# A change to a kernel

A Trainium2 kernel in raw Bass for eight cores. Each change is traced through the code before it is run; then its result is given, and at the end why.

## The inputs

From the reference program:

~~~python
kernel_name = 'mk_seq_preln_d1_jaxref_2048_32a997'
def setup_inputs(seed: int = 0):
    np.random.seed(seed)
    _w = jnp.asarray
    def _L0_attn_setup():
        import jax, jax.numpy as jnp
        import numpy as np
        D_MODEL = 2048
        D_INNER = 4096
        LN_EPS = 1e-05
        key = jax.random.key(seed)
        k1, k2, k3, k4 = jax.random.split(key, 4)
        B, S = (2, 4096)
        x = jax.random.normal(k1, (B, S, D_MODEL), dtype=jnp.float32)
        gamma = jnp.ones((D_MODEL,), dtype=jnp.float32)
        beta = jnp.zeros((D_MODEL,), dtype=jnp.float32)
        W_in = jax.random.normal(k2, (2 * D_INNER, D_MODEL), dtype=jnp.float32) * 0.02
        W_out = jax.random.normal(k3, (D_MODEL, D_INNER), dtype=jnp.float32) * 0.02
        dt_min, dt_max = (0.001, 0.1)
        dt = jax.random.uniform(k4, (D_INNER,), dtype=jnp.float32) * (dt_max - dt_min) + dt_min
        return {'x': x, 'gamma': gamma, 'beta': beta, 'W_in': W_in, 'W_out': W_out, 'dt': dt}
    _L0_attn_in = _L0_attn_setup()
    def _L0_ffn_setup():
        import jax, jax.numpy as jnp
        import numpy as np
        DIM = 2048
        HID = 5632
        ZERO_POINT = 128.0
        def _qlinear(x, wq, scale):
            W = (wq.astype(jnp.float32) - ZERO_POINT) * scale[:, None]
            return jnp.einsum('bsd,hd->bsh', x, W)
        key = jax.random.key(seed)
        ks = jax.random.split(key, 7)
        B, S = (4, 2048)
        sg = jax.random.uniform(ks[1], (HID,)) * (0.02 / np.sqrt(DIM)) + 0.0001
        su = jax.random.uniform(ks[3], (HID,)) * (0.02 / np.sqrt(DIM)) + 0.0001
        sd = jax.random.uniform(ks[5], (DIM,)) * (0.02 / np.sqrt(HID)) + 0.0001
        return {'x': jax.random.normal(ks[0], (B, S, DIM), dtype=jnp.float32), 'wq_gate': jax.random.randint(ks[2], (HID, DIM), 0, 256, dtype=jnp.int32), 's_gate': sg, 'wq_up': jax.random.randint(ks[4], (HID, DIM), 0, 256, dtype=jnp.int32), 's_up': su, 'wq_down': jax.random.randint(ks[6], (DIM, HID), 0, 256, dtype=jnp.int32), 's_down': sd}
    _L0_ffn_in = _L0_ffn_setup()
    _d = {
        "L0_attn_x": _L0_attn_in["x"],
        "L0_attn_gamma": _L0_attn_in["gamma"],
        "L0_attn_beta": _L0_attn_in["beta"],
        "L0_attn_W_in": _L0_attn_in["W_in"],
        "L0_attn_W_out": _L0_attn_in["W_out"],
        "L0_attn_dt": _L0_attn_in["dt"],
        "L0_ffn_wq_gate": _L0_ffn_in["wq_gate"],
        "L0_ffn_s_gate": _L0_ffn_in["s_gate"],
        "L0_ffn_wq_up": _L0_ffn_in["wq_up"],
        "L0_ffn_s_up": _L0_ffn_in["s_up"],
        "L0_ffn_wq_down": _L0_ffn_in["wq_down"],
        "L0_ffn_s_down": _L0_ffn_in["s_down"],
    }
    _x0 = _d["L0_attn_x"]
    _d["L0_attn_x"] = jax.random.normal(jax.random.fold_in(jax.random.key(seed), 1), (4, 8192, 2048), dtype=_x0.dtype)
    del _x0
    return _d
~~~

## The kernel

This version passes the check below. Parts that the changes do not touch are left out, as marked.

~~~python
import math
import numpy as np
import concourse.bass as bass
import concourse.mybir as mybir
from concourse.bass_utils import run_bass_kernel_spmd
from concourse.alu_op_type import AluOpType as OP
F32 = mybir.dt.float32
BF16 = mybir.dt.bfloat16
I32 = mybir.dt.int32
AF = mybir.ActivationFunctionType
AX = mybir.AxisListType.X
NCORES = 8
TPC = 4096
T = 1024
HT = 512
NS = TPC // T
D = 2048
ND = 16
NZ = 32
H = 5632
NH = 44
EPS = 1e-5
# ... lines 23 to 27 left out
NDP = ND // 2
MMT = 0.2155
# ... lines 30 to 34 left out
    def op(self, eng, key, fn, waits=(), lab=None, sem=None):
        self.n += 1
        self.q[eng].append((key, self.n, fn, tuple(waits), lab, sem))
# ... lines 38 to 59 left out
        for key, n, fn, waits, lab, sem in self.q[eng]:
# ... lines 61 to 75 left out
def build_program():
    nc = bass.Bass("TRN2", target_bir_lowering=False, dynamic_dma_scratch_size=4096)
    x_in = nc.dram_tensor("x", [NS, ND, 128, T], F32, kind="ExternalInput")
    xr_in = nc.dram_tensor("xr", [NS, 8, 128, D], F32, kind="ExternalInput")
    idm_in = nc.dram_tensor("idm", [128, 128], F32, kind="ExternalInput")
    out_hbm = nc.dram_tensor("out", [NS, ND, 128, T], F32, kind="ExternalOutput")
    winT = nc.dram_tensor("winT", [2 * NZ, 128, D], F32, kind="ExternalInput")
    woutT = nc.dram_tensor("woutT", [2 * ND, 128, D], F32, kind="ExternalInput")
    wqg = nc.dram_tensor("wqg", [NH, 128, D], I32, kind="ExternalInput")
    wqu = nc.dram_tensor("wqu", [NH, 128, D], I32, kind="ExternalInput")
    wqd = nc.dram_tensor("wqd", [4 * ND, 128, 11 * 128], I32, kind="ExternalInput")
    sg_in = nc.dram_tensor("sgc", [128, NH], F32, kind="ExternalInput")
    su_in = nc.dram_tensor("suc", [128, NH], F32, kind="ExternalInput")
    sd_in = nc.dram_tensor("sdc", [128, ND], F32, kind="ExternalInput")
    gc_in = nc.dram_tensor("gcc", [128, ND], F32, kind="ExternalInput")
    bc_in = nc.dram_tensor("bcc", [128, ND], F32, kind="ExternalInput")
    dtc_in = nc.dram_tensor("dtc", [128, NZ], F32, kind="ExternalInput")
    win_s = nc.dram_tensor("win_s", [2 * NZ, 128, D], BF16, kind="Internal")
    wout_s = nc.dram_tensor("wout_s", [2 * ND, 128, D], BF16, kind="Internal")
    wgu_s = nc.dram_tensor("wgu_s", [NP2, 7, 128, D], BF16, kind="Internal")
# ... lines 96 to 102 stand in the diff
    P = Plan()
    import contextlib
    with contextlib.ExitStack() as st:
        def sb(name, shape, dt):
            return st.enter_context(nc.sbuf_tensor(name, shape, dt))
        ar = sb("ar", [128, 68480], BF16)
        wb = [sb(f"wb{i}", [128, D], BF16) for i in range(NWB)]
# ... lines 110 to 116 stand in the diff
        mr = gs[3]
        ones = sb("ones", [128, 128], F32)
        m128 = sb("m128", [128, 1], F32)
        sgt = sb("sgt", [128, NH], F32)
        sut = sb("sut", [128, NH], F32)
        sdt = sb("sdt", [128, ND], F32)
        gct = sb("gct", [128, ND], F32)
        bct = sb("bct", [128, ND], F32)
        dtw = sb("dtw", [128, NZ], F32)
        sm = sb("sm", [128, 4], F32)
        idf = sb("idf", [128, 128], F32)
        cols = sb("cols", [128, 76], F32)
        pp = [st.enter_context(nc.psum_tensor(f"pp{i}", [128, T], F32)) for i in range(4)]
        xnT = ar[:, 0:ND * T]
        QB, AB, OB = ND * T, 28672, 61440
        def actv(h, lo=0, hi=T):
            return ar[:, AB + h * T + lo:AB + h * T + hi]
# ... lines 134 to 137 left out
        cm = [cols[:, 0:8], cols[:, 8:16]]
        cr = [cols[:, 16:24], cols[:, 24:32]]
        cv, cy, ct = cols[:, 32:40], cols[:, 40:48], cols[:, 48:56]
        vp = [cols[:, 56:64], cols[:, 64:72]]
        cp = cols[:, 72:76]
        xnat = [ar[:, AB + t * 4096:AB + (t + 1) * 4096].bitcast(F32) for t in range(8)]
        xnn = [x[:, :].bitcast(BF16) for x in (xs[0], xs[1], xs[2], xs[3], tb[0], tb[1], ac, r1)]
        idb = gs[3][:, 512:576].bitcast(BF16)
        dmb = [gs[3][:, 0:128], gs[3][:, 128:256]]
        bnb = gs[3][:, 256:280]
        mv = gs[3][:, 288:304]
        def xc(i, k):
            o = (k * 7 + i - 1) * HT
            return ar[:, o:o + HT]
        def xq(i):
            return tbb[:, (i - 1) * HT // 2:i * HT // 2].bitcast(BF16)
        def ax(i, j):
            o = AB + ((i - 1) * NJ + j) * HT
# ... lines 156 to 162 stand in the diff
                     + [f"xl{i}" for i in range(NXS)] + [f"xw{i}" for i in range(NXS)])
        sems = {n: st.enter_context(nc.semaphore("s_" + n)) for n in sem_names}
        P.op("pool", -1001, lambda E: E.dma_start(dtw[:, :], dtc_in[:, :]), lab="cdw", sem="cdw")
        consts = [(idf, idm_in), (gct, gc_in), (bct, bc_in), (sgt, sg_in), (sut, su_in), (sdt, sd_in)]
        for i, (t_, h_) in enumerate(consts):
            P.op("pool", -1000 + i, lambda E, t_=t_, h_=h_: E.dma_start(t_[:, :], h_[:, :]),
                 lab="cst" if i == len(consts) - 1 else None, sem="cst")
        P.op("dve", -1000, lambda E: E.memset(ones[:, :], 1.0 / D), lab="ones")
        P.op("dve", -999, lambda E: E.memset(m128[:, :], -128.0), lab="m128")
        P.op("act", -99, lambda E: E.activation(idb, idf[:, :], AF.Copy), ["cst"], "idb")
        dps = pp[0]
        P.op("dve", -54.45, lambda E: E.tensor_reduce(sm[:, 0:1], dtw[:, :], AX, OP.min), ["cdw"], "dtm0")
        P.op("pe", -54.4, lambda E: E.matmul(dps[0:1, 0:128], sm[:, 0:1], idf[:, :], start=True, stop=True), ["dtm0", "cst"], "dtrow")
        P.op("dve", -52.45, lambda E: E.tensor_reduce(sm[0:1, 2:3], dps[0:1, 0:128], AX, OP.min), ["dtrow"], "dtm1")
        P.op("pe", -52.4, lambda E: E.matmul(dps[:, 256:257], ones[0:1, :], sm[0:1, 2:3], start=True, stop=True), ["dtm1", "ones"], "dtall")
        P.op("dve", -51.4, lambda E: E.tensor_single_scalar(sm[:, 1:2], dps[:, 256:257], float(D), OP.mult), ["dtall"], "dtmin")
# ... lines 179 to 183 left out
        clock = {"t": 0.0, "u": 0}
        free = {}
# ... lines 186 to 195 left out
        def mm_unit(parts, moving, mwait):
            nk = sum(p[3] for p in parts)
            u, t0, t1 = unit(2 * nk * MMT)
            ps = pp[u % 4]
            t = t0
            done = 0
            for kind, idx, k0, n in parts:
                te = t + 2 * n * MMT
                g = slab_use({"win": win_s, "wout": wout_s}[kind][idx], D, [f"st:{kind}:{idx}"], t, te, f"su{len(slabs)}")
                for j in range(n):
                    for hf in range(2):
                        k = k0 + j
                        waits = [f"sl{g}"] if j == 0 and hf == 0 else []
                        if done == 0 and hf == 0 and u >= 4:
                            waits.append(free[u - 4])
# ... lines 211 to 213 left out
                        P.op("pe", t + (2 * j + hf) * MMT,
                             lambda E, ps=ps, hf=hf, g=g, j=j, k=k, a=done == 0, z=done == nk - 1: E.matmul(
# ... lines 216 to 224 left out
        def take_set():
# ... lines 226 to 229 left out
            return v, pp[v % 3], [free[max(u for u in free if u % 4 == v % 3)]]
        def release(u, lab):
            if phase["two"]:
                set_free[u] = [lab]
            else:
                free[u] = lab
        def pe_slot(dur):
            if phase["two"]:
                u, ps, w = take_set()
                t0 = clock["t"]
                clock["t"] = t0 + dur
            else:
# ... lines 242 to 255 stand in the diff
            P.op("act", t0 + .7, lambda E: E.activation(rows[0:n, :], ps[0:n, 0:128], AF.Copy), [f"pt{lab}"], f"pr{lab}")
            release(u, f"pr{lab}")
            P.op("pool", t0 + 1.2, lambda E: E.dma_start(dst, rows[0:n, :]), [f"pr{lab}"], f"vo{lab}", "vo")
            return t0 + 1.2
        def spread(lab, t, dst, src, sem, w):
            P.op("sp", t, lambda E: E.dma_start(dst[:, :], src.rearrange("a p -> (a p)").unsqueeze(0).broadcast_to([128, T])), w, lab, sem)
        jobs = []
        def stream(t, src, waits, use):
            jobs.append((t, len(jobs), src, waits, use))
        def place_streams():
            jobs.sort(key=lambda j: j[:2])
            freed = []
            for i, (t, _, src, waits, use) in enumerate(jobs):
                s = i % NXS
                tl = t - 25.0
                w = list(waits)
                if i >= NXS:
                    labs, tf = freed[i - NXS]
                    w += labs if isinstance(labs, list) else [labs]
                    tl = min(max(tl, tf + 0.001), t - .5)
                P.op("sp", tl, lambda E, s=s, src=src: E.dma_start(xs[s][:, :], src), w, f"x{i}", f"xl{s}")
                freed.append(use(i, s, f"x{i}", t))
        def newton(v, y, c, t, w, lab):
            yi = y.bitcast(I32)
            P.op("dve", t, lambda E: E.tensor_single_scalar(yi, v.bitcast(I32), 1, OP.logical_shift_right), w)
            P.op("dve", t + .01, lambda E: E.tensor_scalar(yi, yi, -1.0, float(MAGIC), OP.mult, OP.add))
            for i in range(3):
# ... lines 283 to 325 stand in the diff
            newton(vp[0][:, lo:hi], cy[:, lo:hi], c, t + .01, (), f"col{s}:{lo}")
            P.op("dve", later, lambda E: E.tensor_single_scalar(v, v, EPS, OP.add))
            newton(v, cr[s % 2][:, lo:hi], c, later + .01, (), None)
        def ln1_stats(s, t, dt):
            nm = cm[s % 2]
            for k in range(8):
                hold = {}
                def one(i, sl, ld, t_, k=k, hold=hold, h=0):
                    hold[h] = sl
                    c = 2 * (k % 2) + h
                    P.op("act", t_ + h * .1, lambda E: E.activation(xs[sl][:, :], xs[sl][:, :], AF.Identity, accum_out=cp[:, c:c + 1]),
                         [ld], f"ss{s}:{k}:{h}")
                    if h == 1:
                        P.op("dve", t_ + 3.0, lambda E: E.tensor_scalar(nm[:, k:k + 1], cp[:, c - 1:c], cp[:, c:c + 1], -1.0 / D,
                                                                      OP.add, OP.mult), [f"ss{s}:{k}:1"], f"nm{s}:{k}")
                        for g in range(2):
                            z = hold[g]
                            P.op("act", t_ + 6.0 + g * .1, lambda E, z=z, g=g: E.activation(
                                xs[z][:, :], xs[z][:, :], AF.Square, bias=nm[:, k:k + 1], accum_out=vp[g][:, k:k + 1]),
                                [f"nm{s}:{k}"], f"sv{s}:{k}:{g}")
                    return f"sv{s}:{k}:{h}", t_ + 6.2
                stream(t + k * dt - .001, xr_in[s, k, :, 0:T], ["T0"], one)
                stream(t + k * dt, xr_in[s, k, :, T:D], ["T0"], lambda i, sl, ld, t_, one=one: one(i, sl, ld, t_, h=1))
            t += 7 * dt + 9.0
            P.op("dve", t, lambda E: E.tensor_tensor(cv, vp[0], vp[1], OP.add), [f"sv{s}:7:1"])
            P.op("dve", t + .01, lambda E: E.tensor_single_scalar(cv, cv, 1.0 / D, OP.mult))
            ln1_columns(s, 0, 8, t + .02, (), t + 7.0)
        def ln1_gather(s, t):
            vc = tb[0][:, 0:32]
            nm, r = cm[s % 2], cr[s % 2]
# ... lines 356 to 362 stand in the diff
            def use(c):
                def f(i, sl, ld, t):
                    P.op("dve", t, lambda E: E.tensor_tensor(xs[sl][:, :], xs[sl][:, :], mu[:, :], OP.subtract), [ld, f"mu{s}"])
                    P.op("dve", t + .1, lambda E: E.tensor_tensor(xs[sl][:, :], xs[sl][:, :], r1[:, :], OP.mult), [f"r12{s}"], f"xm{s}:{c}")
                    P.op("act", t + 1, lambda E: E.activation(xnT[:, c * T:(c + 1) * T], xs[sl][:, :], AF.Identity,
                                                              scale=gct[:, c:c + 1], bias=bct[:, c:c + 1]),
                         [f"xm{s}:{c}", "cst"] + zdone, f"xn{s}:{c}")
                    return f"xn{s}:{c}", t + 1
                return f
            for c in range(ND):
                stream(t + c * dt, x_in[s, c], [], use(c))
        xp = [gs[0], gs[1]]
        xp_free = [[], []]
        def ln2_apply(s, t0, dt, zdone):
            for k in range(8):
                t = t0 + k * dt
                for i in range(2):
                    sl = i
                    c = k + 8 * i
# ... lines 382 to 388 stand in the diff
                x11, x12, x21, x22 = a[:, 0:HT], a[:, HT:T], b[:, 0:HT], b[:, HT:T]
                P.op("act", t + 2, lambda E, x=x11, k=k: E.activation(xc(2, k), x, AF.Copy), [f"xh{s}:{k}"] + zdone)
                P.op("act", t + 2.1, lambda E, x=x22, k=k: E.activation(xc(5, k), x, AF.Copy), [f"xh{s}:{k + 8}"], f"xa{s}:{k}")
                for n, (i, p, q, op_) in enumerate([(1, x11, x22, OP.add), (3, x12, x22, OP.subtract), (4, x21, x11, OP.subtract),
                                                    (6, x11, x12, OP.add), (7, x21, x22, OP.add)]):
                    P.op("dve", t + .5 + n * .01, lambda E, i=i, p=p, q=q, op_=op_, k=k: E.tensor_tensor(xc(i, k), p, q, op_),
                         zdone, f"xv{s}:{k}" if n == 4 else None)
                for i in range(2):
                    xp_free[i] = [f"xv{s}:{k}", f"xa{s}:{k}"]
        def ln2_keep(s, t0, dt):
            for k in range(8):
                t = t0 + k * dt
                hold = {}
                def first(i, sl, ld, t_, k=k, hold=hold):
                    hold["a"] = (sl, ld)
                    return [f"xv{s}:{k}", f"xa{s}:{k}"], t_ + .5 * dt
# ... lines 405 to 411 stand in the diff
                    x11, x12, x21, x22 = a[:, 0:HT], a[:, HT:T], b[:, 0:HT], b[:, HT:T]
                    kept = [f"xcw{s}:{k - 1}"] if k else []
                    P.op("act", t_ + .2 * dt, lambda E: E.activation(xq(2), x11, AF.Copy), [f"xh{s}:{k}"] + kept)
                    P.op("act", t_ + .23 * dt, lambda E: E.activation(xq(5), x22, AF.Copy), [f"xh{s}:{k + 8}"], f"xa{s}:{k}")
                    for n, (i, p, q, op_) in enumerate([(1, x11, x22, OP.add), (3, x12, x22, OP.subtract), (4, x21, x11, OP.subtract),
                                                        (6, x11, x12, OP.add), (7, x21, x22, OP.add)]):
                        P.op("dve", t_ + (.2 + n * .05) * dt, lambda E, i=i, p=p, q=q, op_=op_: E.tensor_tensor(xq(i), p, q, op_),
                             kept, f"xv{s}:{k}" if n == 4 else None)
                    P.op("pool", t_ + .5 * dt, lambda E: E.dma_start(xc_s[s, k], tbb[:, 0:7 * HT // 2].bitcast(BF16)),
                         [f"xv{s}:{k}", f"xa{s}:{k}"], f"xcw{s}:{k}", f"xv{k % 2}")
                    return [f"xv{s}:{k}", f"xa{s}:{k}"], t_ + .5 * dt
                stream(t - .001, x2_s[s, k], [f"x2w{s}:{k}"], first)
                stream(t, x2_s[s, k + 8], [f"x2w{s}:{k + 8}"], second)
        def ln2_load(s, t, dt, w):
            for k in range(8):
                P.op("sp", t + k * dt, lambda E, k=k: E.dma_start(ar[:, k * 7 * HT:(k + 1) * 7 * HT], xc_s[s, k]),
                     w + [f"xcw{s}:{k}"], f"xk{s}:{k}", f"xk{k}")
        q_freed = []
        def staging(t, src):
# ... lines 431 to 437 left out
            assert tl < t
            P.op("sp", tl, lambda E: E.dma_start(qi_f[s], src), ws, f"q{i}", f"qi{s}")
            return qi_f[s], f"q{i}"
        MS = [(0, 5), (0, 2), (1, 5), (1, 2), (0, 1), (1, 1), (0, 3), (0, 4), (1, 3), (1, 4), (0, 6), (0, 7), (1, 6), (1, 7)]
        groups = [("gu", p, g) for p in range(NP2) for g in range(2)] + [("dn", q * NDP + d, 0) for q in range(2) for d in range(NDP)]
        def stored(kind, a, g, i):
            return f"st:{kind}:{a}:{g}:{i}"
        def dst_of(kind, a, g, i):
            if kind == "gu":
# ... lines 447 to 452 stand in the diff
        def convert(j, t, dt):
            kind, a, g = groups[j]
            if kind == "gu":
                w_ = (wqg, wqu)[g]
                srcs = [w_[a, :, 0:1024], w_[a, :, 1024:2048], w_[a + NP2, :, 0:1024], w_[a + NP2, :, 1024:2048]]
                n = 1024
            else:
# ... lines 460 to 462 left out
            tiles = [qo[0], qa[0], qa[1], qo[1]]
            A = [x[:, 0:n] for x in tiles]
            name = ["c3", "c12", "c21", "c4"]
            before = {0: ["c6"], 1: ["c7"], 2: ["c6"], 3: ["c2"]}
            for m, b in enumerate([0, 3, 1, 2]):
# ... lines 468 to 498 left out
        def a_moving(k, hf):
            return actv(k, hf * HT, (hf + 1) * HT)
        clock["t"] = 0.0
        nconv = 0
        def gate_block(s, e, zu, gu):
# ... lines 504 to 506 left out
                zls, gls, tzs, tgs = (zls, zls), (gls, gls), (tzs, tzs), (tgs, tgs)
            for hf in range(2):
                zl, gl, tz, tg = zls[hf], gls[hf], tzs[hf], tgs[hf]
                i = 2 * e + hf
                n = f"{s}:{e}:{hf}"
                A, B, C = gh(3 * (i % 2)), gh(3 * (i % 2) + 1), gh(3 * (i % 2) + 2)
                pzh, pgh = pz[:, hf * HT:(hf + 1) * HT], pg[:, hf * HT:(hf + 1) * HT]
                P.op("dve", tz + .1 + hf * .1, lambda E, A=A, pzh=pzh: E.tensor_scalar(A, pzh, 15.0, -15.0, OP.min, OP.max),
# ... lines 515 to 521 stand in the diff
                    A, pzh, dtw[:, e:e + 1], A, OP.mult, OP.mult), [f"sz{n}", "dtw"], f"zt{n}")
                P.op("dve", tg + .6 + hf * .1, lambda E, B=B, C=C: E.tensor_tensor(B, B, C, OP.mult), [f"sg{n}"], f"bc{n}")
                ad = [s_out_last[s - 1]] if s > 0 else [f"nz{e // 4}"]
                P.op("dve", tg + .65 + hf * .1, lambda E, A=A, B=B, e=e, hf=hf: E.tensor_tensor(
                    actv(e, hf * HT, (hf + 1) * HT), A, B, OP.mult), ad, f"ac{n}")
            free[u_z] = f"zt{s}:{e}:1"
            free[u_g] = f"gc{s}:{e}:1"
        s_out_last = {}
        z_last = {}
        for t, at in enumerate([-60, -59, -58, -57, -56, -55, -54, -33.0]):
            P.op("sp", at, lambda E, t=t: E.dma_start(xnat[t], xr_in[0, t]), (), f"xi{t}", f"xi{t}")
        vb, vq = vp[1], cr[1]
        def stats_dve(t, at):
            for j in range(4):
                P.op("dve", at + .1 * j, lambda E, j=j: E.bn_stats(bnb[:, 6 * j:6 * j + 6], xnat[t][:, j * 512:(j + 1) * 512]), [f"xi{t}"])
# ... lines 537 to 542 left out
        def first_half(h, by_dve, t_col, t_norm, t_tr):
# ... lines 544 to 559 left out
            for c in range(ND):
                ps = pp[c % 4][:, HT:T]
# ... lines 562 to 566 left out
                dst = xnT[:, c * T + h * HT:c * T + (h + 1) * HT]
# ... lines 568 to 583 left out
        for i in range(4):
            u, _, _ = unit(0)
            d = 16 * MMT
            g = slab_use(win_s[i], D, [f"st:win:{i}"], i * d, 21.5 + (i + 1) * d, f"su{len(slabs)}")
            for hf in range(2):
                for k in range(ND):
# ... lines 590 to 595 left out
                    if k == 0:
                        w += [f"xn0:1:{12 + i}"] if hf else [f"sl{g}"]
                    last = k == ND - 1
                    P.op("pe", t, lambda E, u=u, g=g, hf=hf, k=k: E.matmul(
                        pp[u][:, hf * HT:(hf + 1) * HT], wb[g % NWB][:, k * 128:(k + 1) * 128], xnT[:, k * T + hf * HT:k * T + (hf + 1) * HT],
                        start=k == 0, stop=k == ND - 1), w, (f"su{g}" if hf else f"h0:{i}") if last else None)
            first.append((u, pp[u], (f"h0:{i}", f"su{g}"), ([21.2, 22.9, 23.6, 25.3][i], 21.5 + (i + 1) * d)))
        clock["t"] = 21.5 + 64 * MMT
        conv_at = []
        for s in range(NS):
            tz0 = clock["t"] if s else 0.0
            nxt = s + 1 < NS
            step = 2 * 32 * MMT
            if nxt:
                ln1_stats(s + 1, tz0 + 40.0, 38.0)
# ... lines 611 to 619 stand in the diff
                    continue
                if s == 0 and e == 6:
                    ln1_out(0)
                if nxt and e == 25:
                    t = ln1_out(s + 1)
# ... lines 625 to 648 stand in the diff
                u, ps, lab, t1 = mm_unit([("wout", 2 * d, 0, 16), ("wout", 2 * d + 1, 16, 16)], a_moving,
                                         lambda k: f"ac{s}:{k}:1")
                def use(d=d, ps=ps, lab=lab, s=s):
# ... lines 652 to 671 stand in the diff
                if nxt:
                    conv_at += [(to0, clock["t"], 4)]
            if s == NS - 1:
                conv_to = to0
        j = 0
        for a, b, n in conv_at:
            for i in range(n):
                convert(j, a + i * (b - a) / n, (b - a) / n)
# ... lines 680 to 686 stand in the diff
        r_free = [[last_gate] for _ in range(4)]
        r_rot = [0]
        z_free = [[free[max(u for u in free if u % 4 == 3)]] for _ in range(2)]
        u11, g12, g21, g11 = gs[2][:, 0:HT], gs[2][:, HT:T], gs[3][:, 0:HT], gs[3][:, HT:T]
        def duo(tag, nk, late, moving, mwait, slab_of):
            sets_ = [take_set() for _ in range(2)]
            X = [x[1][:, 0:HT] for x in sets_]
            Y = [x[1][:, HT:T] for x in sets_]
            Z = [pp[3][:, 0:HT], pp[3][:, HT:T]]
# ... lines 696 to 699 left out
            t = clock["t"]
# ... lines 701 to 705 left out
            for n in range(14):
                key, src, ncol, kept, off, opens, closes = slab_of(n, *MS[n])
# ... lines 708 to 716 left out
            for n, k0, k1 in runs:
# ... lines 718 to 721 left out
                sl, off = first[n, "g"]
                for k in range(k0, k1):
                    w = list(mwait(i, k))
# ... lines 725 to 790 left out
        def dn_duo(s, q, w):
# ... lines 792 to 798 left out
            dst = y_s if q == 0 else out_hbm
            for g in range(2):
# ... lines 801 to 803 left out
                def rows(dd, first, early, late, g=g, r=r, d=d):
                    src = x2_s[s, dd] if q == 0 else y_s[s, dd]
                    kept = f"x2w{s}:{dd}" if q == 0 else f"yw{s}:{dd}"
                    sd = sdt[:, dd:dd + 1]
                    def use(i, sl, ld, t):
                        def add(at, half, ps, ws, lab):
                            v = xs[sl][:, half]
                            P.op("dve", at, lambda E: E.scalar_tensor_tensor(v, ps, sd, v, OP.mult, OP.add), ws, lab)
                        add(te[g, 1] + .4 + .1 * (dd >= 8), first, r, [ld, f"rr{tag}:{g}", "cst"], f"pr{tag}:{dd}")
                        (eh, eb, el, em), (lh, lb, ll, lm) = early, late
                        add(te[g, em] + .1, eh, eb, [f"m{tag}:{g}:{em}"], el)
                        add(te[g, lm] + .1, lh, lb, [f"m{tag}:{g}:{lm}"], ll)
                        done = f"{'yw' if q == 0 else 'ow'}{s}:{dd}"
                        P.op("pool", te[g, lm] + .6, lambda E: E.dma_start(dst[s, dd], xs[sl][:, :]), [ll], done, f"xw{sl}")
                        return done, te[g, lm] + 8.0
                    stream(te[g, 1] + .3 + .01 * (dd >= 8), src, [kept], use)
                rows(d, lo, (hi, X[g], f"e12{tag}:{g}", 3), (lo, Y[g], f"e11{tag}:{g}", 7))
                rows(d + 8, hi, (lo, Y[g], f"e21{tag}:{g}", 4), (hi, X[g], f"e22{tag}:{g}", 6))
                r_free[ri] = [f"pr{tag}:{d + 8}"]
# ... lines 823 to 856 stand in the diff
        for i in range(direct):
            bf, n, kept, t0, t1, last = slabs[i]
            src = winT[i] if i < 2 * NZ else woutT[i - 2 * NZ]
            t = t0 - 14.0 if i else -21.0
            view, ld = staging(t, src)
            slot = wb[i % NWB]
            w = [ld] + ([slabs[i - NWB][5]] + slabs[i - NWB][2] if i >= NWB else [])
            if i % 2:
                P.op("act", t, lambda E, slot=slot, view=view: E.activation(slot[:, :], view, AF.Copy, bias=0.0, scale=1.0),
                     w, f"sl{i}")
            else:
                P.op("dve", t, lambda E, slot=slot, view=view: E.tensor_copy(slot[:, :], view), w, f"sl{i}")
            q_freed.append((f"sl{i}", t))
            P.op("pool", t + 1, lambda E, bf=bf, slot=slot: E.dma_start(bf, slot[:, :]), [f"sl{i}"], kept[0], f"ws{i % NWB}")
        for g in range(direct, len(slabs)):
            src, n, kept, t0, t1, last = slabs[g]
# ... lines 873 to 878 left out
        with nc.Block() as blk:
            @blk.gpsimd
            def _(e):
                for s in sems.values():
                    e.sem_clear(s)
        with nc.Block() as blk:
            @blk.sync
            def _(e):
                P.emit("sp", e, sems)
            @blk.tensor
            def _(e):
                P.emit("pe", e, sems)
            @blk.vector
            def _(e):
                P.emit("dve", e, sems)
            @blk.scalar
            def _(e):
                P.emit("act", e, sems)
            @blk.gpsimd
            def _(e):
# ... lines 899 to 939 left out
~~~

## The check

Each version is built for the chip and then run in the instruction-level simulator with its race detector on. The run must end, and the outputs must be finite and agree with the reference within bounds. A version can fail by a data race, a semaphore race, a deadlock, NaN or inf, wrong values, a read of memory that it has not written, or a refusal by the build. The simulator fills memory that was never written with NaN and refuses most reads of bytes that still belong to an earlier tile.

## Change 1, to the kernel above

~~~diff
--- before.py
+++ after.py
@@ -96,7 +96,6 @@
     wdn_s = nc.dram_tensor("wdn_s", [2 * NDP, 7, 128, NJ * 128], BF16, kind="Internal")
     vec_s = nc.dram_tensor("vec_s", [NS, 32, 128], F32, kind="Internal")
     vec2_s = nc.dram_tensor("vec2_s", [NS, 16, 128], F32, kind="Internal")
-    acc_s = nc.dram_tensor("acc_s", [NS, 128, T], F32, kind="Internal")
     x2_s = nc.dram_tensor("x2_s", [NS, ND, 128, T], F32, kind="Internal")
     y_s = nc.dram_tensor("y_s", [NS, ND, 128, T], F32, kind="Internal")
     xc_s = nc.dram_tensor("xc_s", [NS, 8, 128, 7 * HT], BF16, kind="Internal")
@@ -110,7 +109,8 @@
         xs = [sb(f"xs{i}", [128, T], F32) for i in range(NXS)]
         tbb = sb("tbb", [128, 2 * T], F32)
         tb = [tbb[:, 0:T], tbb[:, T:2 * T]]
-        gs = [sb(f"gs{i}", [128, T], F32) for i in range(4)]
+        gsb = sb("gsb", [128, 4 * T], F32)
+        gs = [gsb[:, i * T:(i + 1) * T] for i in range(4)]
         mu = sb("mu", [128, T], F32)
         r1 = sb("r1", [128, T], F32)
         ac = sb("ac", [128, T], F32)
@@ -156,7 +156,7 @@
             return ar[:, o:o + HT]
         def gh(i):
             return gs[i // 2][:, (i % 2) * HT:(i % 2 + 1) * HT]
-        sem_names = (["pe", "dve", "act", "pool", "cst", "cdw", "aw", "al", "vo", "vmu", "vr", "vs", "vmr"] + [f"xi{i}" for i in range(8)]
+        sem_names = (["pe", "dve", "act", "pool", "cst", "cdw", "vo", "vmu", "vr", "vs", "vmr", "vmb"] + [f"xi{i}" for i in range(8)]
                      + [f"wb{i}" for i in range(NWB)] + [f"ws{i}" for i in range(NWB)]
                      + [f"qi{i}" for i in range(NQI)] + [f"qb{i}" for i in range(3)] + [f"qs{i}" for i in range(5)]
                      + [f"xp{i}" for i in range(2)] + [f"xk{i}" for i in range(8)] + ["xv0", "xv1"]
@@ -242,14 +242,18 @@
                 u, t0, _ = unit(dur)
                 ps, w = pp[u % 4], ([free[u - 4]] if u >= 4 else [])
             return u, ps, w, t0
-        def column_sums(src_label, dst, lab, w2=()):
-            u, ps, w, t0 = pe_slot(2.0)
-            for j in range(8):
-                P.op("pe", t0 + .2 * j, lambda E, j=j: E.matmul(ps[:, j:j + 1], ac[:, j * 128:(j + 1) * 128], ones[:, 0:1], start=True, stop=True),
-                     [src_label, "ones"] + w if j == 0 else [], f"pe{lab}" if j == 7 else None)
-            P.op("dve", t0 + 2.1, lambda E: E.tensor_copy(dst, ps[:, 0:8]), [f"pe{lab}"] + list(w2), lab)
+        def column_sums(pairs, dst, lab):
+            u, ps, w, t0 = pe_slot(2.0 * len(pairs))
+            for n, (tile, ready) in enumerate(pairs):
+                for j in range(8):
+                    P.op("pe", t0 + 2.0 * n + .2 * j, lambda E, n=n, j=j, tile=tile: E.matmul(
+                        ps[:, 8 * n + j:8 * n + j + 1], tile[:, j * 128:(j + 1) * 128], ones[:, 0:1], start=True, stop=True),
+                         [ready, "ones"] + (w if n == 0 else []) if j == 0 else [],
+                         f"pe{lab}" if (n, j) == (len(pairs) - 1, 7) else None)
+            t1 = t0 + 2.0 * len(pairs) + .1
+            P.op("dve", t1, lambda E: E.tensor_copy(dst, ps[:, 0:8 * len(pairs)]), [f"pe{lab}"], lab)
             release(u, lab)
-            return t0 + 2.1
+            return t1
         def rows_out(lab, src, n, rows, dst, w):
             u, ps, wp, t0 = pe_slot(.6)
             P.op("pe", t0, lambda E: E.matmul(ps[0:n, 0:128], src, idf[:, :], start=True, stop=True), w + wp, f"pt{lab}")
@@ -283,43 +287,30 @@
                 P.op("dve", t + .02 + i / 30, lambda E: E.tensor_tensor(c, y, y, OP.mult))
                 P.op("dve", t + .03 + i / 30, lambda E: E.scalar_tensor_tensor(c, c, -0.5, v, OP.mult, OP.mult))
                 P.op("dve", t + .04 + i / 30, lambda E: E.scalar_tensor_tensor(y, c, 1.5, y, OP.add, OP.mult), (), lab if i == 2 else None)
-        def acc_load(s, t, w):
-            P.op("sp", t, lambda E: E.dma_start(ac[:, :], acc_s[s]), [f"asw{s}"] + w, f"alf{s}", "al")
-        def ln2_tiles():
+        def mean_tile(s):
+            return gsb[:, HT:HT + T] if s < NS - 1 else ar[:, OB:OB + 2 * T].bitcast(F32)
+        def square_tile(s):
+            return gs[2] if s < NS - 1 else ar[:, OB + 4 * T:OB + 6 * T].bitcast(F32)
+        def ln2_columns(s):
             if phase["two"]:
-                return tbb[:, 1792:1824], tbb[:, 1824:1952]
-            return tb[0][:, 0:32], tb[0][:, 128:256]
-        def ln2_mean(tag, w=()):
-            vc, _ = ln2_tiles()
-            column_sums(f"al{tag}", vc[:, 0:8], f"cm{tag}", w)
-        def ln2_mean_out(s, tag, w):
-            vc, rt = ln2_tiles()
-            t = rows_out(f"m{tag}", vc[:, 0:8], 8, rt, vec2_s[s, 0:8], [f"cm{tag}"])
-            spread(f"{tag}mu", t + 8.0, mu, vec2_s[s, 0:8], "vmu", [f"vom{tag}"] + w)
-        def ln2_var(tag):
-            vc, _ = ln2_tiles()
-            t = column_sums(f"{tag}v{ND - 1}", vc[:, 16:24], f"cv{tag}")
-            P.op("dve", t + .1, lambda E: E.tensor_single_scalar(vc[:, 16:24], vc[:, 16:24], EPS, OP.add))
-            newton(vc[:, 16:24], vc[:, 8:16], vc[:, 24:32], t + .2, (), f"cr{tag}")
-        def ln2_var_out(s, tag, w):
-            vc, rt = ln2_tiles()
-            t = rows_out(f"r{tag}", vc[:, 8:16], 8, rt, vec2_s[s, 8:16], [f"cr{tag}"])
-            spread(f"{tag}r1", t + 8.0, r1, vec2_s[s, 8:16], "vr", [f"vor{tag}"] + w)
-        def ln_var(tag, t, dt, src, w):
-            def use(c):
-                def f(i, s, ld, t):
-                    P.op("dve", t, lambda E: E.tensor_tensor(xs[s][:, :], xs[s][:, :], mu[:, :], OP.subtract),
-                         [ld, f"{tag}mu"], f"{tag}c{c}")
-                    P.op("act", t + .5, lambda E: E.activation(xs[s][:, :], xs[s][:, :], AF.Square), [f"{tag}c{c}"], f"{tag}q{c}")
-                    if c == 0:
-                        P.op("dve", t + 3, lambda E: E.tensor_copy(ac[:, :], xs[s][:, :]), [f"{tag}q{c}"], f"{tag}v{c}")
-                    else:
-                        P.op("dve", t + 3, lambda E: E.tensor_tensor(ac[:, :], ac[:, :], xs[s][:, :], OP.add),
-                             [f"{tag}q{c}"], f"{tag}v{c}")
-                    return f"{tag}v{c}", t + 3
-                return f
-            for c in range(ND):
-                stream(t + c * dt, src[c], w(c), use(c))
+                vc, rt = tbb[:, 1792:1840], tbb[:, 1840:1968]
+            else:
+                vc, rt = tb[0][:, 256:304], tb[0][:, 384:512]
+            m, y, q, c = [vc[:, 8 * i:8 * i + 8] for i in range(4)]
+            d = vc[:, 32:48]
+            t = column_sums([(tb[1], f"as{s}:{ND - 1}"), (square_tile(s), f"aq{s}:{ND - 1}")], d, f"cs{s}")
+            m_, q_ = d[:, 0:8], d[:, 8:16]
+            P.op("dve", t + 8.0, lambda E: E.tensor_tensor(c, m_, m_, OP.mult))
+            P.op("dve", t + 8.1, lambda E: E.tensor_tensor(q, q_, c, OP.subtract))
+            P.op("dve", t + 8.2, lambda E: E.tensor_scalar(q, q, 0.0, EPS, OP.max, OP.add))
+            newton(q, y, c, t + 8.3, (), None)
+            P.op("dve", t + 8.6, lambda E: E.tensor_tensor(m, m_, cm[s % 2], OP.subtract), (), f"cf{s}")
+            return vc[:, 0:16], rt
+        def ln2_out(s, tiles):
+            rows_out(f"b{s}", tiles[0], 16, tiles[1], vec2_s[s], [f"cf{s}"])
+        def ln2_vectors(s, t, w):
+            spread(f"f{s}mu", t, mu, vec2_s[s, 0:8], "vmu", [f"vob{s}"] + w)
+            spread(f"f{s}r1", t + .1, r1, vec2_s[s, 8:16], "vr", [f"vob{s}"] + w)
         def ln1_columns(s, lo, hi, t, w, later):
             v, c = cv[:, lo:hi], ct[:, lo:hi]
             P.op("dve", t, lambda E: E.tensor_scalar(vp[0][:, lo:hi], v, 1.0 + EPS, EPS * EPS, OP.mult, OP.add), w)
@@ -356,7 +347,7 @@
             P.op("dve", t, lambda E: E.tensor_single_scalar(vc[:, 0:8], nm, -1.0, OP.mult), ["tr1:15"] if s == 0 else [])
             P.op("dve", t + .01, lambda E: E.tensor_copy(vc[:, 8:16], cy))
             P.op("dve", t + .02, lambda E: E.tensor_single_scalar(vc[:, 16:24], r, 1.0, OP.add))
-            P.op("dve", t + .03, lambda E: E.tensor_tensor(vc[:, 24:32], vc[:, 0:8], r, OP.mult), (), f"vc{s}")
+            P.op("dve", t + .03, lambda E: E.tensor_tensor(vc[:, 24:32], vc[:, 0:8], vc[:, 16:24], OP.mult), (), f"vc{s}")
         def ln1_out(s):
             return rows_out(f"a{s}", tb[0][:, 0:32], 32, tb[0][:, 128:256], vec_s[s], [f"vc{s}"])
         def ln1_apply(s, t, dt, zdone):
@@ -382,7 +373,7 @@
                     P.op("sp", t - .55 * dt + i * .1, lambda E, sl=sl, c=c: E.dma_start(xp[sl][:, :], x2_s[s, c]),
                          [f"x2w{s}:{c}"] + xp_free[sl], f"xp{s}:{c}", f"xp{sl}")
                     P.op("dve", t + i * .2, lambda E, sl=sl: E.tensor_tensor(xp[sl][:, :], xp[sl][:, :], mu[:, :], OP.subtract),
-                         [f"xp{s}:{c}"])
+                         [f"xp{s}:{c}", f"f{s}mu"])
                     P.op("dve", t + .1 + i * .2, lambda E, sl=sl: E.tensor_tensor(xp[sl][:, :], xp[sl][:, :], r1[:, :], OP.mult),
                          [f"f{s}r1"], f"xh{s}:{c}")
                 a, b = xp
@@ -405,7 +396,7 @@
                 def second(i, sl, ld, t_, k=k, hold=hold):
                     tiles = [hold["a"], (sl, ld)]
                     for n, (z, l) in enumerate(tiles):
-                        P.op("dve", t_ + n * .06 * dt, lambda E, z=z: E.tensor_tensor(xs[z][:, :], xs[z][:, :], mu[:, :], OP.subtract), [l])
+                        P.op("dve", t_ + n * .06 * dt, lambda E, z=z: E.tensor_tensor(xs[z][:, :], xs[z][:, :], mu[:, :], OP.subtract), [l, f"f{s}mu"])
                         P.op("dve", t_ + (n * .06 + .03) * dt, lambda E, z=z: E.tensor_tensor(xs[z][:, :], xs[z][:, :], r1[:, :], OP.mult),
                              [f"f{s}r1"], f"xh{s}:{k + 8 * n}")
                     a, b = xs[tiles[0][0]], xs[tiles[1][0]]
@@ -447,6 +438,7 @@
                 n = MS.index((g, i))
                 return wgu_s[a, n // 2, :, (n % 2) * 1024:(n % 2 + 1) * 1024]
             return wdn_s[a, i - 1]
+        kept_done = [stored(*groups[-1], i) for i in (3, 4, 7, 2, 6)]
         o_uses = [[] for _ in range(5)]
         o_rot = [0]
         q_labels = []
@@ -515,7 +507,7 @@
                      [zl], f"zc{n}")
                 P.op("act", tz + .5 + hf * .1, lambda E, A=A: E.activation(A, A, AF.Sigmoid), [f"zc{n}"], f"sz{n}")
                 P.op("dve", tg + .1 + hf * .1, lambda E, B=B, pgh=pgh: E.tensor_scalar(B, pgh, 15.0, -15.0, OP.min, OP.max),
-                     [gl], f"gc{n}")
+                     [gl] + ([f"x2{s - 1}:{ND - 1}"] if s and e == 0 else []), f"gc{n}")
                 P.op("act", tg + .3 + hf * .1, lambda E, B=B, C=C: E.activation(C, B, AF.Sigmoid),
                      [f"gc{n}"] + ([f"bc{s}:{e - 1}:{hf}"] if e else []), f"sg{n}")
                 P.op("dve", tz + 2.0 + hf * .1, lambda E, A=A, pzh=pzh, e=e: E.scalar_tensor_tensor(
@@ -611,9 +603,6 @@
                 ln1_gather(s + 1, tz0 + 40.0 + 7 * 38.0 + 9.0 + 8.0)
                 if s == 0:
                     ln1_gather(0, 63.0)
-            else:
-                acc_load(0, tz0 + 2.0, [f"x2{s - 1}:{ND - 1}"])
-                ln_var("f0", tz0 + 58.0, 16.0, [x2_s[0, c] for c in range(ND)], lambda c: [f"x2w0:{c}"])
             for e in range(NZ):
                 if s == 0 and e < 2:
                     gate_block(0, e, first[2 * e], first[2 * e + 1])
@@ -625,24 +614,23 @@
                     was = [f"xm{s}:15"] if s else ["tr1:15"]
                     spread(f"mu{s + 1}", t + 8.0, mu, vec_s[s + 1, 0:8], "vmu", [f"voa{s + 1}"] + was)
                     spread(f"r12{s + 1}", t + 8.1, r1, vec_s[s + 1, 8:16], "vr", [f"voa{s + 1}"] + was)
-                if not nxt and e == 1:
-                    ln2_mean("f0")
-                if not nxt and e == 2:
-                    ln2_mean_out(0, "f0", [f"xm{s}:15"])
-                if not nxt and e == 25:
-                    ln2_var("f0")
-                if not nxt and e == 26:
-                    ln2_var_out(0, "f0", [f"xm{s}:15"])
+                if not nxt and e == 4:
+                    ln2_vectors(0, clock["t"], [f"xm{s}:15"])
+                if s and e == 2:
+                    ln2_out(s - 1, c2)
                 if e == 27:
                     t = clock["t"]
-                    was = [f"voa{s}"] + ([f"x2{s - 1}:15"] if s else ["tr1:15"])
-                    spread(f"S{s}", t, ac, vec_s[s, 16:24], "vs", was + ([] if nxt else ["pecvf0"]))
+                    was = [f"voa{s}"] + ([f"w{s - 1}:15"] if s else ["tr1:15"])
+                    spread(f"S{s}", t, ac, vec_s[s, 16:24], "vs", was)
                     spread(f"MR{s}", t + .1, mr, vec_s[s, 24:32], "vmr", was)
                 zu = mm_unit([("win", 2 * e, 0, 16)], z_moving, lambda k: f"xn{s}:{k}" if s else None)
+                if s and e == 0:
+                    c2 = ln2_columns(s - 1)
                 gu = mm_unit([("win", 2 * e + 1, 0, 16)], z_moving, lambda k: None)
                 gate_block(s, e, zu, gu)
                 z_last[s] = gu[2]
             to0 = clock["t"]
+            spread(f"MU{s}", to0 + 6.0, mean_tile(s), vec_s[s, 0:8], "vmb", [f"voa{s}"] + ([f"ac{s}:{NZ - 1}:1"] if nxt else kept_done))
             if nxt:
                 ln1_apply(s + 1, to0 + 9.0, 12.0, [z_last[s]])
             for d in range(ND):
@@ -652,20 +640,24 @@
                     def f(i, sl, ld, t):
                         P.op("dve", t, lambda E: E.tensor_tensor(xs[sl][:, :], xs[sl][:, :], ac[:, :], OP.mult), [ld, f"S{s}"])
                         P.op("dve", t + .1, lambda E: E.tensor_tensor(xs[sl][:, :], xs[sl][:, :], mr[:, :], OP.subtract), [f"MR{s}"])
-                        P.op("dve", t + 5.2, lambda E: E.tensor_tensor(xs[sl][:, :], xs[sl][:, :], ps[:, :], OP.add),
-                             [lab], f"x2{s}:{d}")
+                        P.op("dve", t + 5.2, lambda E: E.tensor_tensor(xs[sl][:, :], xs[sl][:, :], ps[:, :], OP.add), [lab], f"w{s}:{d}")
+                        P.op("act", t + 6.3, lambda E: E.activation(ps[:, :], xs[sl][:, :], AF.Square), [f"w{s}:{d}"], f"sq{s}:{d}")
+                        aw, aq = tb[1], square_tile(s)
                         if d == 0:
-                            P.op("dve", t + 6.4, lambda E: E.tensor_copy(tb[1], xs[sl][:, :]), [f"asw{s - 1}"] if s else [f"tr1:{ND - 1}"], f"as{s}:{d}")
+                            P.op("dve", t + 6.4, lambda E: E.tensor_copy(aw, xs[sl][:, :]), [] if s else [f"tr1:{ND - 1}"], f"as{s}:{d}")
+                            P.op("dve", t + 7.6, lambda E: E.tensor_copy(aq[:, :], ps[:, :]),
+                                 [f"sq{s}:{d}"] + ([] if s < NS - 1 else kept_done), f"aq{s}:{d}")
                         else:
-                            P.op("dve", t + 6.4, lambda E: E.tensor_tensor(tb[1], tb[1], xs[sl][:, :], OP.add), (), f"as{s}:{d}")
-                        P.op("pool", t + 5.7, lambda E: E.dma_start(x2_s[s, d], xs[sl][:, :]), [f"x2{s}:{d}"],
+                            P.op("dve", t + 6.4, lambda E: E.tensor_tensor(aw, aw, xs[sl][:, :], OP.add), (), f"as{s}:{d}")
+                            P.op("dve", t + 7.6, lambda E: E.tensor_tensor(aq[:, :], aq[:, :], ps[:, :], OP.add), [f"sq{s}:{d}"], f"aq{s}:{d}")
+                        P.op("pool", t + 7.7, lambda E: E.tensor_tensor(xs[sl][:, :], xs[sl][:, :], mean_tile(s)[:, :], OP.add),
+                             [f"as{s}:{d}", f"sq{s}:{d}", f"MU{s}"], f"x2{s}:{d}")
+                        P.op("pool", t + 7.8, lambda E: E.dma_start(x2_s[s, d], xs[sl][:, :]), [f"x2{s}:{d}"],
                              f"x2w{s}:{d}", f"xw{sl}")
-                        if d == ND - 1:
-                            P.op("pool", t + 7.0, lambda E: E.dma_start(acc_s[s], tb[1]), [f"as{s}:{d}"], f"asw{s}", "aw")
-                        return [f"x2w{s}:{d}", f"as{s}:{d}"], t + 13.0
+                        return f"x2w{s}:{d}", t + 16.0
                     return f
                 stream(t1 - 5.0, x_in[s, d], [], use())
-                free[u] = f"x2{s}:{d}"
+                free[u] = f"aq{s}:{d}"
             s_out_last[s] = lab
             if s:
                 conv_at += [(tz0 + 12.0 * (s == 1), to0, 18 if s == NS - 1 else 17)]
@@ -680,7 +672,7 @@
                 j += 1
         assert j == len(groups)
         conv_done = [f"c6:{len(groups) - 1}", f"c21:{len(groups) - 1}"]
-        kept_done = [o_uses[o][0] for o in range(5)]
+        assert set(kept_done) == {o_uses[o][0] for o in range(5)}
         phase["two"] = True
         last_gate = f"ac{NS - 1}:{NZ - 1}:1"
         RT = [gs[0][:, 0:HT], gs[0][:, HT:T], gs[1][:, 0:HT], gs[1][:, HT:T]]
@@ -823,34 +815,27 @@
             return f"m{tag}:1:7"
         xp_free[0] = xp_free[1] = [last_gate]
         ln2_apply(0, conv_to + 16.0, 24.0, [z_last[NS - 1]] + conv_done)
-        gates = [f"x2{NS - 1}:{ND - 1}"]
-        war = [s_out_last[NS - 1]] + kept_done
+        gates = [f"w{NS - 1}:{ND - 1}"]
+        war = [s_out_last[NS - 1], f"x2{NS - 1}:{ND - 1}"] + kept_done
         r_free[:] = [xp_free[0]] * 4
         for s in range(NS):
             nxt = s + 1 < NS
-            tag = f"f{s + 1}"
-            src = [x2_s[s + 1, c] for c in range(ND)] if nxt else None
-            wx = lambda c, s=s: [f"x2w{s + 1}:{c}"]
             for q in range(2):
                 t0 = clock["t"]
                 if nxt and q == 0:
-                    acc_load(s + 1, t0 + .5, [f"pecvf{s}", f"x2{NS - 1}:{ND - 1}"])
-                    ln_var(tag, t0 + 76.0, 10.4, src, wx)
+                    ln2_vectors(s + 1, t0 + 60.0, [f"xh{s}:15"])
                 if nxt and q == 1:
                     ln2_keep(s + 1, t0 + 4.0, 29.0)
                 for j in range(NJ):
-                    if nxt and j == 1 and q == 0:
-                        ln2_mean(tag, [] if s else [f"asw{NS - 1}"])
-                    if nxt and j == 2 and q == 0:
-                        ln2_mean_out(s + 1, tag, [f"xh{s}:15"])
+                    if (s, q, j) == (0, 0, 1):
+                        c2 = ln2_columns(NS - 1)
+                        war = war + [f"pecs{NS - 1}"]
+                    if (s, q, j) == (0, 0, 3):
+                        ln2_out(NS - 1, c2)
                     gates, zl = gu_pair(s, q, j, gates, war)
                 if nxt and q == 1:
                     ln2_load(s + 1, clock["t"] + 1.0, 12.0, [zl])
                 for w in range(NDP // 2):
-                    if nxt and q == 0 and w == 0:
-                        ln2_var(tag)
-                    if nxt and q == 0 and w == 1:
-                        ln2_var_out(s + 1, tag, [f"xh{s}:15"])
                     dl = dn_duo(s, q, w)
                 war = [dl]
         direct = 2 * NZ + 2 * ND
~~~

### Trace

1. Hunks in order.
 - `acc_s` goes. `gs` become views of one `gsb`. Semaphores `aw`, `al` leave and `vmb` arrives.
 - `column_sums` takes pairs, 16 PSUM columns.
 - The `ln_var` pass over x2 goes. `mean_tile`, `square_tile`, `ln2_columns`, `ln2_out` and `ln2_vectors` arrive.
 - `vc[:, 24:32]` becomes mean*(1+r).
 - The `mu` subtractions gain wait `f{s}mu`. `kept_done` is named early. `gc` at e == 0 waits `x2{s-1}:15`.
 - `MU{s}` spread is new. The output stage makes w, sq, as, aq, then a Pool add and store.
 - Phase two changes `gates` and `war` and moves the calls.

2. Algebra. w = x(1+r) - mean(1+r) + attn and x2 = w + mean, which equals the old x + (x-mean)r + attn. The variance of x2 is that of w, since mean is constant per token. `cm` holds -mean, so `m_ - cm` is mean(w)+mean. Both sums use `ones` = 1/2048. `max(q,0)+EPS` precedes newton. The values agree.

3. Is `cm[s % 2]` still alive? In stage s, `ln2_columns(s-1)` reads cm[(s-1)%2], and `ln1_stats(s+1)` writes that same half. The read is keyed near tz0+6.9+4.1+8.6 = tz0+19.6. The first `nm` write is at about tz0+43, on the same DVE queue, so the read comes first.

4. Mean tile for s < 3: gsb[512:1536] is gh(1) and gh(2). `MU{s}` waits `ac{s}:31:1`, the last gate op, by which i=62 (gh0..2) and i=63 (gh3..5) are finished. In the next stage zc writes gh(0) and gh(3), outside the tile. gh(1) is written by `gc`, which now waits `x2{s-1}:15`. gh(2) is written by ScalarE after `gc`. No overlap is left.

5. Square tile gs[2] is gh(4), gh(5). It is read by PE in `pecs{s-1}`, placed between zu and gu. The first rewrite of gh(4) is `gc{s}:0:1`, which waits gu's label. The Trainium skill's TensorE page says matmuls complete in program order, so gu finished implies the sums finished. gh(5) follows `gc`.

6. Tiles for s = 3: OB..OB+2048 and OB+4096..OB+6144 = 67584, inside 68480, each 1024 fp32. `kept_done` guards both MU3 and `aq3:0`. ax(7,j) starts at index 66+j, so j=0 lands at OB+1024, in the mean tile; `war` carries `x2{3}:15`. Indices 72 to 76, the square tile, are reached at j=6..10, and `pecs3` joins `war` at j=1. The equality asserted for `kept_done` depends on lines left out.

7. PSUM. The ScalarE Square writes `ps` after w has read it. `aq` waits `sq`, and has one PSUM input. The next matmul in that tile waits `free[u] = aq`. For the extra unit at e=0: with d=15 as U, zu is U+1, the sums U+2, gu U+3; free[U-3], free[U-2], free[U-1] all exist. Output is fp32, so the write dtype is legal. The Pool add has only SBUF operands.

8. Small tiles. In phase one, tb[0] 256:304 and 384:512 miss ln1's 0:32 and 128:256. In phase two, tbb 1792:1840 lies inside tb[1], which PE is summing, but the copy into 1824:1840 waits the sums' last matmul. xq stops at 1792. tb[1] is restarted by `as{s}:0` on DVE after `cs{s-1}`, which waited PE. Rows `vc[:, 0:16]` are m then y, matching vec2_s 0:8 and 8:16.

9. Waits on vectors. `f0` overwrites mu and r1 after `xm3:15`. `f{s+1}` waits `xh{s}:15`, whose chain waited on the earlier `f{s}mu` and `f{s}r1`. `vmb`: MU0 is awaited by Pool before `x2{0}:15`, which precedes gc1 and so `ac1:31:1`, which MU1 waits. That stays serial.

10. `vo` is shared by every `rows_out` DMA, 16 each. Pool order: voa0 16, voa1 32, vob0 48, voa2 64, vob1 80, voa3 96, vob2 112, vob3 128. Can a waiter be met by two of them? Old code spread each ln2 row block soon after its store, so the vom wait stood before vor. Now the spreads are far away.

11. SP's waits in key order: mu1 needs 32 with exactly voa0 and voa1 issued. S0's 16 follows with 32 already observed. mu2 needs 64 with four issued; this covers vob0. vob1 descends from stage-2 gates, whose data needed mu2, so it is issued after that wait. mu3 needs 96 with six issued and covers vob1. f0 (48) and f1 (80) are therefore below values already seen.

12. vob2 is issued at s=3, e=2. Its only reader is `ln2_vectors(2, ...)`, called in phase two at s=1, q=0. vob3 is issued in phase two at (0,0,3), much earlier in the program. Does anything wait for 112 before vob3 goes? f0 waits vob0, MU3 waits voa3, f1 waits vob1, and vob3 itself waits `prb3` on ScalarE. None waits on `vob2` itself. So SP's wait for 112 may see 96 plus a mix of vob2's and vob3's sixteen increments.

13. The Trainium skill's DMA page says a DMA's engines finish independently, and that two DMAs in flight on one semaphore can satisfy the earlier one's wait before its data has landed. Same-queue issue does not order their completion. Here the wait for `vob2` at 112 is likely ambiguous because vob3's 16 may fill in. The earlier pairs escaped since SP first waited for the total of what was issued. Whether hidden lines of `emit` make Pool wait on the previous DMA of a semaphore is not printed.

14. Deadlock test: Pool x2 waits MU, MU waits the gate end or, at s=3, the conversion stores. PE's outputs need the gates, their slabs and `free[u-4]`. `gc{s}:0` waits x2{s-1}:15, which needs nothing later in DVE order. The placement of the last stores against to0+6 is left out; nothing printed closes a cycle.

15. Weighing: data tiles, PSUM and algebra hold. The one fault suspected is SP's wait for `vob2` on `vo` while vob3 is likely unordered with it, a semaphore race in the ordering whatever the timing. The forecast is failure there, with doubt about the hidden emitter.

Verdict before the run: it fails with a semaphore race (chance of passing: 40 in 100).

### Result

The version passed the check. It also gave the right result on a Trainium2 chip.

## Why change 1 passed

A near version failed with a data race:

~~~text
RaceCondition: Single-core race (core 0)
WRITE(gs0) without proper synchronization with prior op READ(gs0) which is Pool instruction #140, but this WRITE is only synchronized with Pool instructions through #131.
Prior Instruction I-53562 :  PL TensorTensor out=[dt.float32@xs2_set:[[1024, 128], [1, 1024]]] in=[dt.float32@xs2_set:[[1024, 128], [1, 1024]], dt.float32@gs0_set:[[1024, 128], [1, 1024]]] op=AluOpType.add  update:S[s_pool]++1
[cut]
~~~

From that version to this one:

~~~diff
--- before.py
+++ after.py
@@ -110,5 +110,6 @@
         tbb = sb("tbb", [128, 2 * T], F32)
         tb = [tbb[:, 0:T], tbb[:, T:2 * T]]
-        gs = [sb(f"gs{i}", [128, T], F32) for i in range(4)]
+        gsb = sb("gsb", [128, 4 * T], F32)
+        gs = [gsb[:, i * T:(i + 1) * T] for i in range(4)]
         mu = sb("mu", [128, T], F32)
         r1 = sb("r1", [128, T], F32)
@@ -288,5 +289,5 @@
                 P.op("dve", t + .04 + i / 30, lambda E: E.scalar_tensor_tensor(y, c, 1.5, y, OP.add, OP.mult), (), lab if i == 2 else None)
         def mean_tile(s):
-            return gs[0] if s < NS - 1 else ar[:, OB:OB + 2 * T].bitcast(F32)
+            return gsb[:, HT:HT + T] if s < NS - 1 else ar[:, OB:OB + 2 * T].bitcast(F32)
         def square_tile(s):
             return gs[2] if s < NS - 1 else ar[:, OB + 4 * T:OB + 6 * T].bitcast(F32)
@@ -507,5 +508,5 @@
                 P.op("act", tz + .5 + hf * .1, lambda E, A=A: E.activation(A, A, AF.Sigmoid), [f"zc{n}"], f"sz{n}")
                 P.op("dve", tg + .1 + hf * .1, lambda E, B=B, pgh=pgh: E.tensor_scalar(B, pgh, 15.0, -15.0, OP.min, OP.max),
-                     [gl], f"gc{n}")
+                     [gl] + ([f"x2{s - 1}:{ND - 1}"] if s and e == 0 else []), f"gc{n}")
                 P.op("act", tg + .3 + hf * .1, lambda E, B=B, C=C: E.activation(C, B, AF.Sigmoid),
                      [f"gc{n}"] + ([f"bc{s}:{e - 1}:{hf}"] if e else []), f"sg{n}")
~~~

The riskiest place is the life of the mean tile. Pool reads it for every `x2{s}:{d}`, and the next stage's gates soon reuse the same scratch. For s < 3 it is now `gsb[:, HT:HT + T]`, exactly `gh(1)` and `gh(2)`. The first gates write `gh(0)` and `gh(3)` through `zc` with only `[zl]`, and both lie outside it. `gh(1)` is first rewritten by `gc`, which at e == 0 now waits `x2{s - 1}:{ND - 1}`, the last Pool add. `gh(2)` is written by the sigmoid `sg`, which waits `gc`.

The near version returned `gs[0]`, that is `gh(0)` and `gh(1)`, and `gc` waited only `[gl]`. The message shows a write to gs0 ordered with Pool through #131, while Pool #140, an add of gs0 into xs2, still read it. The writer is not named; likely it is the first `zc` or `gc` of a stage. The wait on `gc` alone would leave `zc` writing `gh(0)`; the one buffer `gsb` lets the tile begin at `gh(1)`.

The rule comes from the message: a write needs a wait that reaches the last read on another engine. The square tile is held by `gu`'s label, since the TensorE page states that matmuls complete in program order. The chip run gave the right result.

The trace in hindsight. Steps 12 and 13 made the forecast. They took the wait for `vob2` at 112 on `vo` as open to vob3's increments. The skill page's warning about two DMAs in flight on one semaphore is sound, but no printed line shows both in flight without an ordering. Step 13 itself named `emit` as not printed, and step 15 still ranked the suspicion as the fault. The checked run reported no semaphore race. The printed code did not support that forecast.

Step 6 has a small miscount: OB+4096 to OB+6144 covers `ax` indices 72 to 75, reached at j=6 to 9, not 72 to 76 and j=6 to 10. The guard it names, `pecs3` joining `war` at j=1, still precedes them. Step 4 had closed the real risk correctly, with both the tile's offset and the new wait.

To carry over. When a tile is lent from scratch that the next stage reuses, list the first writer of each half of it and check that each one reaches the last read on the other engine. A suspicion whose deciding order has not been traced should lower confidence rather than become the forecast fault.
